# A change to a kernel

A Trainium2 kernel in Tile. Each change is traced through the code before it is run; then its result is given, and at the end why.

## The inputs

The reference program's inputs, by name, type and shape:

~~~text
x: float32 [4, 512, 512]
ctx_2048: float32 [4, 512, 512]
g_xattn: float32 [2]
g_ffn: float32 [2]
L0_xattn_w: float32 [512]
L0_xattn_u: float32 [512]
L0_ffn_w1: float32 [2048, 512]
L0_ffn_w2: float32 [2048, 512]
L0_ffn_w3: float32 [512, 2048]
L1_xattn_wq: float32 [512, 512]
L1_xattn_bq: float32 [512]
L1_xattn_wkv: float32 [1024, 512]
L1_xattn_bkv: float32 [1024]
L1_xattn_wp: float32 [512, 512]
L1_xattn_bp: float32 [512]
L1_ffn_gamma: float32 [512]
L1_ffn_W: float32 [512, 512]
~~~

## The kernel

This version passes the check below.

~~~python
import math
from itertools import islice
from contextlib import ExitStack
import concourse.bass as bass
import concourse.tile as tile
from concourse import mybir
from concourse.masks import make_identity
from concourse._compat import with_exitstack
F32 = mybir.dt.float32
F32R = mybir.dt.float32r
BF16 = mybir.dt.bfloat16
I8 = mybir.dt.int8
I32 = mybir.dt.int32
AF = mybir.ActivationFunctionType
ALU = mybir.AluOpType
AX = mybir.AxisListType
PSUM = bass.MemoryType.PSUM
DRAM = bass.MemoryType.DRAM
P = 128
MAGIC = 12582912.0
LN_EPS = 1e-5
RMS_EPS = 1e-6
NEG_INF = -1e38
@with_exitstack
def kernel_body(
    ctx: ExitStack,
    tc: tile.TileContext,
    x: bass.AP,
    cond: bass.AP,
    g_xattn: bass.AP,
    g_ffn: bass.AP,
    wkv_w: bass.AP,
    wkv_u: bass.AP,
    w1: bass.AP,
    w2: bass.AP,
    w3: bass.AP,
    wq: bass.AP,
    bq: bass.AP,
    wkv: bass.AP,
    bkv: bass.AP,
    wp: bass.AP,
    bp: bass.AP,
    gamma: bass.AP,
    wf: bass.AP,
    out: bass.AP,
):
    nc = tc.nc
    NB, T, D = x.shape
    FF = w1.shape[0]
    NT, NC, NF = T // P, D // P, FF // D
    NH, DH = 16, 32
    NP = NH // 2
    QSCALE = 1.0 / math.sqrt(DH)
    GS = 64
    ROWS = 7
    NG = D // GS
    cp = ctx.enter_context(tc.tile_pool(name="const", bufs=1))
    st = ctx.enter_context(tc.tile_pool(name="state", bufs=4))
    sm = ctx.enter_context(tc.tile_pool(name="small", bufs=4))
    ring = ctx.enter_context(tc.tile_pool(name="ring", bufs=4))
    ff = ctx.enter_context(tc.tile_pool(name="ffn", bufs=2))
    wk = ctx.enter_context(tc.tile_pool(name="wkv", bufs=1))
    psum = {}
    dr = ctx.enter_context(tc.tile_pool(name="scratch", bufs=1, space=DRAM))
    ident = cp.tile([P, P], F32, name="ident")
    make_identity(nc, ident)
    identb = cp.tile([P, P], BF16, name="identb")
    nc.vector.tensor_copy(identb, ident)
    ones = cp.tile([P, P], F32, name="ones")
    nc.gpsimd.memset(ones, 1.0)
    comb = cp.tile([P, 2, DH], F32, name="comb")
    for i in range(2):
        nc.vector.tensor_tensor(
            comb[:, i, :],
            ident[:, 2 * DH * i : 2 * DH * i + DH],
            ident[:, 2 * DH * i + DH : 2 * DH * (i + 1)],
            ALU.add,
        )
    magic = cp.tile([P, 2], F32, name="magic")
    nc.gpsimd.memset(magic[:, 0:1], MAGIC)
    nc.gpsimd.memset(magic[:, 1:2], -MAGIC)
    wqT = cp.tile([P, NC, D], BF16, name="wqT")
    wpT = cp.tile([P, NC, D], BF16, name="wpT")
    wfT = cp.tile([P, NC, D], BF16, name="wfT")
    gates = cp.tile([P, 4], F32, name="gates")
    wc = cp.tile([P, NC], F32, name="wc")
    uc = cp.tile([P, NC], F32, name="uc")
    wcn = cp.tile([P, NC], F32, name="wcn")
    ucn = cp.tile([P, NC], F32, name="ucn")
    bqc = cp.tile([P, NC], F32, name="bqc")
    bp_b = cp.tile([P, D], F32, name="bp_b")
    gamma_b = cp.tile([P, D], F32, name="gamma_b")
    sq = cp.tile([P, NC], F32, name="sq")
    swp_b = cp.tile([P, D], F32, name="swp_b")
    coef = cp.tile([P, 4], F32, name="coef")
    wD = [[dr.tile([P, NC, D], F32, name=f"wD{m}_{f}") for f in range(NF)] for m in range(3)]
    cD = [dr.tile([P, NC, T], F32, name=f"cD{b}") for b in range(NB)]
    kD = [[dr.tile([2, P, T], F32, name=f"kD{b}_{g}") for g in range(NC)] for b in range(NB)]
    vD = [dr.tile([P, NT, D], F32, name=f"vD{b}") for b in range(NB)]
    qD = [[dr.tile([2, P, T], F32, name=f"qD{b}_{g}") for g in range(NC)] for b in range(NB)]
    def psum_tile(name, tag, dtype=F32):
        pool, bufs = psum["now"]
        return pool.tile([P, D], dtype, name=name, tag=tag, bufs=bufs[tag])
    def bank(name, dtype=F32):
        return psum_tile(name, "m", dtype)
    def behind(ins, other):
        tc.add_manual_dep(
            ins.ins,
            other.ins.name,
            mybir.DependencyInfo(
                mybir.DependencyClass.NoSync, mybir.DependencyReason.DATA
            ),
        )
    def blocks(a):
        return a.rearrange("p (c q) -> p c q", q=P)
    def bcast(row):
        return row.unsqueeze(0).to_broadcast([P, row.shape[0]])
    def columns(row):
        return row.rearrange("(c p) -> p c", p=P)
    def rsqrt(v, n):
        half = sm.tile([P, n], I32, name="rs_half", tag="rs_half")
        nc.vector.tensor_scalar(half, v.bitcast(I32), 1, None, ALU.logical_shift_right)
        y = sm.tile([P, n], F32, name="rs_y", tag="rs_y")
        nc.vector.tensor_scalar(
            y.bitcast(I32), half, -1.0, float(0x5F3759DF), ALU.mult, ALU.add
        )
        for _ in range(3):
            t = sm.tile([P, n], F32, name="rs_t", tag="rs_t")
            nc.vector.scalar_tensor_tensor(t, y, -0.5, v, ALU.mult, ALU.mult)
            nc.vector.tensor_tensor(t, t, y, ALU.mult)
            y2 = sm.tile([P, n], F32, name="rs_y", tag="rs_y")
            nc.vector.scalar_tensor_tensor(y2, t, 1.5, y, ALU.add, ALU.mult)
            y = y2
        return y
    def layernorm(xb, rms=False, tiles=range(NT), pinned=False):
        n = len(tiles)
        mv = sm.tile([P, n, 2], F32, name="mv", tag="mv")
        for i, t in enumerate(tiles):
            s6 = sm.tile([P, 6], F32, name="s6", tag="s6")
            stats = nc.vector.bn_stats(s6, xb[:, t, :])
            if pinned:
                tc.keep_in_program_order(stats)
            nc.vector.bn_aggr(mv[:, i, :], s6)
        v = sm.tile([P, n], F32, name="ln_v", tag="ln_v")
        if rms:
            nc.vector.tensor_scalar(v, mv[:, :, 1], LN_EPS, RMS_EPS, ALU.add, ALU.mult)
            nc.vector.tensor_tensor(v, v, mv[:, :, 1], ALU.add)
        else:
            nc.vector.tensor_scalar(v, mv[:, :, 1], LN_EPS, None, ALU.add)
        y = rsqrt(v, n)
        r = sm.tile([P, 2, n], F32, name="ln_r", tag="ln_r", bufs=6)
        nc.vector.tensor_copy(r[:, 0, :], y)
        nc.vector.scalar_tensor_tensor(r[:, 1, :], mv[:, :, 0], -1.0, y, ALU.mult, ALU.mult)
        return {t: (r[:, 0, i : i + 1], r[:, 1, i : i + 1]) for i, t in enumerate(tiles)}
    def centred(dst, xb, r, t):
        nc.scalar.activation(dst, xb[:, t, :], AF.Identity, bias=r[t][1], scale=r[t][0])
    def absmax(dst, src):
        nc.vector.tensor_reduce(dst, src, AX.X, ALU.max, apply_absolute_value=True)
    def quantise(dst, src, rscale, lo, hi=127.0):
        nc.vector.tensor_scalar(src, src, rscale, hi, ALU.mult, ALU.min)
        nc.vector.tensor_scalar(src, src, lo, MAGIC, ALU.max, ALU.add)
        nc.vector.tensor_scalar(dst, src, MAGIC, None, ALU.subtract)
    def int8_scale(s, r, amax):
        nc.vector.tensor_scalar(s, amax, 1.0 / 127.0, 1e-8, ALU.mult, ALU.max)
        nc.vector.reciprocal(r, s)
    def transposed_rows(dst, src, r):
        nc.scalar.activation(src, src, AF.Identity, bias=magic[:, 0:1], scale=r)
        pt = bank("qr_ps")
        for c in range(NC):
            nc.tensor.transpose(pt[:, c * P : (c + 1) * P], src[:, c * P : (c + 1) * P], ident)
        nc.scalar.activation(dst, blocks(pt), AF.Identity, bias=magic[:, 1:2])
    def split(half, src, bias):
        nc.scalar.activation(half[:, 0, :], src, AF.Identity, bias=bias)
        nc.vector.scalar_tensor_tensor(
            half[:, 1, :], src, bias, half[:, 0, :].bitcast(F32), ALU.add, ALU.subtract
        )
    first = {}
    def prepare(pool):
        for i, g in enumerate((g_xattn, g_ffn)):
            nc.sync.dma_start(out=gates[:, 2 * i : 2 * i + 2], in_=bcast(g))
        nc.scalar.activation(gates, gates, AF.Tanh)
        with nc.allow_non_contiguous_dma(reason="a few short vectors, once"):
            nc.sync.dma_start(out=wc, in_=columns(wkv_w))
            nc.sync.dma_start(out=uc, in_=columns(wkv_u))
            nc.sync.dma_start(out=bqc, in_=columns(bq))
        nc.vector.tensor_scalar(bqc, bqc, QSCALE, None, ALU.mult)
        nc.vector.tensor_scalar(wcn, wc, -1.0, None, ALU.mult)
        nc.vector.tensor_scalar(ucn, uc, -1.0, None, ALU.mult)
        yield
        def load(src):
            wn = pool.tile([P, NC, D], F32, name="wn", tag="wn", bufs=2)
            nc.sync.dma_start(out=wn, in_=src.rearrange("(j p) c -> p j c", p=P))
            return wn
        def transposed(src, dst, alternate):
            for c in range(NC):
                pt = bank("wt_ps", BF16)
                for j in range(NC):
                    nc.tensor.transpose(
                        pt[:, j * P : (j + 1) * P], src[:, j, c * P : (c + 1) * P], identb
                    )
                if (c + alternate) % 2:
                    nc.scalar.copy(dst(c), pt)
                else:
                    nc.vector.tensor_copy(dst(c), pt)
        def abs_sum(dst, wn):
            part = sm.tile([P, GS], F32, name="w_part", tag="w_part", bufs=1)
            pieces = wn.rearrange("p j c -> p (j c)").rearrange("p (a c) -> p a c", a=GS)
            nc.vector.tensor_reduce(part, pieces, AX.X, ALU.add, apply_absolute_value=True)
            nc.vector.tensor_reduce(dst, part, AX.X, ALU.add)
        def mean_abs(sums, count):
            tot = bank("tot_ps")[:, 0:1]
            nc.tensor.matmul(tot, lhsT=ones, rhs=sums, start=True, stop=True)
            m = sm.tile([P, 1], F32, name="mean", tag="mean")
            nc.vector.tensor_scalar(m, tot, 1.0 / count, None, ALU.mult)
            return m
        def piece(m, f):
            return (w1, w2)[m][f * D : (f + 1) * D, :] if m < 2 else w3[:, f * D : (f + 1) * D]
        asum = cp.tile([P, 3, NF, NC], F32, name="asum")
        def mean(m):
            s = sm.tile([P, 1], F32, name="asum1", tag="asum1")
            nc.vector.tensor_reduce(
                s, asum[:, m].rearrange("p f j -> p (f j)"), AX.X, ALU.add
            )
            return mean_abs(s, FF * D)
        def magnitudes(m, f, wn, engine):
            if engine is nc.vector:
                nc.vector.tensor_reduce(
                    asum[:, m, f, :], wn, AX.X, ALU.add, apply_absolute_value=True
                )
                return
            sg = pool.tile([P, NC, D], BF16, name="sg", tag="sg")
            for j in range(NC):
                nc.scalar.activation(
                    sg[:, j, :], wn[:, j, :], AF.Abs, accum_out=asum[:, m, f, j : j + 1]
                )
        def signs(m, f):
            if (m, f) in early:
                return early.pop((m, f))
            wn = load(piece(m, f))
            if m == 2 or f == 0:
                magnitudes(m, f, wn, nc.scalar)
            sg = pool.tile([P, NC, D], BF16, name="sg", tag="sg")
            nc.scalar.activation(sg, wn, AF.Sign)
            wT = ring.tile([P, NC, D], F32R, name="wT", tag="w")
            transposed(sg, lambda c: wT[:, c, :], m + f)
            nc.sync.dma_start(out=wD[m][f], in_=wT.bitcast(F32))
            if m == 2 and f == NF - 1:
                nc.vector.tensor_tensor(coef[:, 2:3], mean(2), gates[:, 2:3], ALU.mult)
            return wT
        early = {}
        first["signs"] = signs
        for f in range(1, NF):
            for m in range(2):
                engine = nc.vector if f == 2 and m else nc.scalar
                magnitudes(m, f, load(piece(m, f)), engine)
                yield
        for m in range(2):
            early[m, 0] = signs(m, 0)
            yield
        nc.vector.tensor_scalar(coef[:, 0:1], mean(0), 0.5, None, ALU.mult)
        nc.vector.tensor_tensor(coef[:, 1:2], coef[:, 0:1], mean(1), ALU.mult)
        yield
        for src, dst in ((wq, wqT), (wp, wpT)):
            wn = load(src)
            am = sm.tile([P, NC], F32, name="w_am", tag="w_am")
            absmax(am, wn)
            s = sq if src is wq else cp.tile([P, NC], F32, name="sp")
            r = sm.tile([P, NC], F32, name="w_r", tag="w_r")
            int8_scale(s, r, am)
            wi = pool.tile([P, NC, D], BF16, name="wi", tag="sg")
            for j in range(NC):
                quantise(wi[:, j, :], wn[:, j, :], r[:, j : j + 1], -127.0)
            transposed(wi, lambda c: dst[:, c, :], 0)
            if src is wq:
                nc.vector.tensor_scalar(sq, sq, QSCALE, None, ALU.mult)
            yield
        pb = bank("pb_ps")
        for j in range(NC):
            full = pool.tile([P, P], F32, name="w_full", tag="w_full")
            nc.vector.tensor_copy(full, s[:, j : j + 1].to_broadcast([P, P]))
            nc.tensor.transpose(pb[:, j * P : (j + 1) * P], full, ident)
        nc.vector.tensor_scalar(swp_b, pb, gates[:, 1:2], None, ALU.mult)
        nc.sync.dma_start(out=bp_b, in_=bcast(bp))
        nc.vector.tensor_scalar(bp_b, bp_b, gates[:, 1:2], None, ALU.mult)
        nc.sync.dma_start(out=gamma_b, in_=bcast(gamma))
        yield
        wn = load(wf)
        fsum = cp.tile([P, 1], F32, name="fsum")
        abs_sum(fsum, wn)
        mf = mean_abs(fsum, D * D)
        nc.vector.tensor_scalar(mf, mf, 1e-5, None, ALU.add)
        nc.vector.tensor_scalar(
            coef[:, 3:4], mf, gates[:, 3:4], 1.0 / 127.0, ALU.mult, ALU.mult
        )
        rf = cp.tile([P, 1], F32, name="rf")
        nc.vector.reciprocal(rf, mf)
        wi = pool.tile([P, NC, D], BF16, name="wi", tag="sg")
        for j in range(NC):
            quantise(wi[:, j, :], wn[:, j, :], rf, -1.0, 1.0)
        transposed(wi, lambda c: wfT[:, c, :], 0)
        yield
    class Context:
        def __init__(self, pool):
            self.pool = pool
            self.bkc = pool.tile([P, NC], F32, name="bkc")
            self.bv_b = pool.tile([P, D], F32, name="bv_b")
            self.wkvT = pool.tile([P, NC, 2 * D], F32, name="wkvT")
            self.cT = {}
        def transposed(self, dst, src):
            pt = bank("ct_ps")
            for c in range(NC):
                nc.tensor.transpose(
                    pt[:, c * P : (c + 1) * P], src[:, c * P : (c + 1) * P], ident
                )
            nc.scalar.copy(dst, blocks(pt))
        def load(self, b, cn=None):
            if cn is None:
                cn = self.fetch(cond[b])
            self.cT[b] = cT = self.pool.tile([P, NC, T], F32, name=f"cT{b}", tag="cT")
            for t in range(NT):
                self.transposed(cT[:, :, t * P : (t + 1) * P], cn[:, t, :])
            nc.sync.dma_start(out=cD[b], in_=cT)
        def fetch(self, src, to=None):
            if to is None:
                wn = self.pool.tile([P, NC, D], F32, name="cn", tag="wn", bufs=2)
            else:
                wn = to.tile([P, NC, D], F32, name="wkv_n", tag="w")
            nc.sync.dma_start(out=wn, in_=src.rearrange("(j p) c -> p j c", p=P))
            return wn
        def weights(self):
            wn = [self.fetch(wkv[i * D : (i + 1) * D, :], ring) for i in range(2)]
            with nc.allow_non_contiguous_dma(reason="a short vector, once"):
                nc.sync.dma_start(out=self.bkc, in_=columns(bkv[0:D]))
            nc.sync.dma_start(out=self.bv_b, in_=bcast(bkv[D : 2 * D]))
            yield
            for j in range(2 * NC):
                self.transposed(
                    self.wkvT[:, :, j * P : (j + 1) * P], wn[j // NC][:, j % NC, :]
                )
                if j % 2:
                    yield
        def keys_values(self, b):
            if b not in self.cT:
                self.load(b)
                yield
            cT = self.cT[b]
            for g in range(NC):
                kp = bank("k_ps")
                for c in range(NC):
                    nc.tensor.matmul(
                        kp,
                        lhsT=self.wkvT[:, c, g * P : (g + 1) * P],
                        rhs=cT[:, c, :],
                        start=(c == 0),
                        stop=(c == NC - 1),
                    )
                half = self.pool.tile([P, 2, T], F32R, name="k_half", tag="k_half")
                split(half, kp, self.bkc[:, g : g + 1])
                nc.sync.dma_start(
                    out=kD[b][g].rearrange("i p t -> p i t"), in_=half.bitcast(F32)
                )
                yield
            for t in range(NT):
                vp = bank("v_ps")
                for c in range(NC):
                    nc.tensor.matmul(
                        vp,
                        lhsT=cT[:, c, t * P : (t + 1) * P],
                        rhs=self.wkvT[:, c, D : 2 * D],
                        start=(c == 0),
                        stop=(c == NC - 1),
                    )
                V = self.pool.tile([P, D], F32, name="V", tag="V", bufs=2)
                nc.vector.tensor_tensor(V, vp, self.bv_b, ALU.add)
                nc.sync.dma_start(out=vD[b][:, t, :], in_=V)
                yield
    def load_batch(b):
        xb = st.tile([P, NT, D], F32, name=f"xb{b}", tag="xb")
        nc.sync.dma_start(out=xb, in_=x[b].rearrange("(t p) d -> p t d", p=P))
        return xb
    def wkv_layer(b, xb, cT=None):
        kT = wk.tile([P, NC, T], F32, name=f"wk_k{b}", tag="wk_k")
        r = layernorm(xb, pinned=b > 0)
        for t in range(NT):
            xn = wk.tile([P, D], F32, name="wk_xn", tag="wk_xn")
            centred(xn, xb, r, t)
            pt = bank("wk_ps")
            for c in range(NC):
                nc.tensor.transpose(
                    pt[:, c * P : (c + 1) * P], xn[:, c * P : (c + 1) * P], ident
                )
            nc.scalar.copy(kT[:, :, t * P : (t + 1) * P], blocks(pt))
            yield
        for c in range(NC):
            def row(name):
                if cT is not None and c % 2:
                    return ff.tile([P, T + 1], F32, name=name, tag="ff_a", bufs=3)
                return wk.tile([P, T + 1], F32, name=name, tag=name)
            if cT is not None:
                v = cT[b][:, c, :]
            else:
                v = wk.tile([P, T], F32, name="wk_v", tag="wk_v")
                nc.sync.dma_start(out=v, in_=cD[b][:, c, :])
            k = kT[:, c, :]
            w_c, u_c, w_n, u_n = (a[:, c : c + 1] for a in (wc, uc, wcn, ucn))
            o = row("wk_o")
            nc.gpsimd.memset(o[:, 0:1], NEG_INF)
            nc.vector.tensor_tensor_scan(
                o[:, 1:], w_c.to_broadcast([P, T]), k, NEG_INF, ALU.add, ALU.max
            )
            if cT is not None:
                e = ring.tile([P, 4, T], F32, name="wk_e", tag="w")
            else:
                e = wk.tile([P, 4, T], F32, name="wk_e", tag="wk_e")
            z = row("wk_p")[:, 0:T]
            nc.vector.tensor_tensor(z, k, o[:, 0:T], ALU.subtract)
            for i, (sign, at) in enumerate(((1.0, u_c), (-1.0, w_c), (-1.0, u_n), (1.0, w_n))):
                nc.scalar.activation(e[:, i, :], z, AF.Relu, bias=at, scale=sign)
            nc.scalar.activation(e, e, AF.Exp, scale=-1.0)
            yield
            A, E2, E, A2 = (e[:, i, :] for i in range(4))
            q = row("wk_q")
            p = row("wk_p")
            nc.gpsimd.memset(q[:, 0:1], 0.0)
            nc.gpsimd.memset(p[:, 0:1], 0.0)
            nc.vector.tensor_tensor_scan(q[:, 1:], A2, E2, 0.0, ALU.mult, ALU.add)
            nc.gpsimd.tensor_tensor(E2, E2, v, ALU.mult)
            nc.vector.tensor_tensor_scan(p[:, 1:], A2, E2, 0.0, ALU.mult, ALU.add)
            den = E2
            nc.vector.tensor_tensor(den, A, q[:, 0:T], ALU.mult)
            nc.gpsimd.tensor_tensor(den, den, E, ALU.add)
            for h in range(2):
                half = den[:, h * (T // 2) : (h + 1) * (T // 2)]
                nc.vector.reciprocal(half, half)
            yield
            nc.gpsimd.tensor_tensor(E, E, v, ALU.mult)
            nc.gpsimd.tensor_tensor(A, A, p[:, 0:T], ALU.mult)
            nc.gpsimd.tensor_tensor(A, A, E, ALU.add)
            nc.vector.tensor_tensor(den, A, den, ALU.mult)
            pt = bank("wy_ps")
            for t in range(NT):
                nc.tensor.transpose(
                    pt[:, t * P : (t + 1) * P], den[:, t * P : (t + 1) * P], ident
                )
            xc = xb[:, :, c * P : (c + 1) * P]
            nc.vector.scalar_tensor_tensor(xc, blocks(pt), gates[:, 0:1], xc, ALU.mult, ALU.add)
            yield
    def grouped(a):
        return a.rearrange("p (g c) -> p g c", c=GS)
    def quantised_parts(src, tag, bufs, pool=None):
        s = sm.tile([P, NG], F32, name="qg_s", tag="qg_s")
        absmax(s, grouped(src))
        nc.vector.tensor_scalar(s, s, 1e-5, 1.0 / 127.0, ALU.max, ALU.mult)
        r = sm.tile([P, NG], F32, name="qg_r", tag="qg_r")
        nc.vector.reciprocal(r, s)
        qi = ff.tile([P, D], I8, name="qg_i", tag="qg_i", bufs=1)
        nc.vector.tensor_tensor(
            grouped(qi), grouped(src), r.unsqueeze(2).to_broadcast([P, NG, GS]), ALU.mult
        )
        qb = ff.tile([P, D], BF16, name="qg_b", tag="qg_b", bufs=1)
        nc.scalar.copy(qb, qi)
        nc.gpsimd.tensor_tensor(
            grouped(src), grouped(qb), s.unsqueeze(2).to_broadcast([P, NG, GS]), ALU.mult
        )
        pt = bank("tp_ps")
        for c in range(NC):
            nc.tensor.transpose(pt[:, c * P : (c + 1) * P], src[:, c * P : (c + 1) * P], ident)
        part = (pool or ff).tile([P, 2, D], F32R, name=tag, tag=tag, bufs=bufs)
        nc.scalar.copy(part[:, 0, :], pt)
        nc.vector.tensor_tensor(
            part[:, 1, :], pt, part[:, 0, :].bitcast(F32), ALU.subtract
        )
        return part
    def ffn_layer(xb, pool=None):
        r = layernorm(xb)
        xparts, wT, hparts, acc = {}, {}, {}, {}
        size = NT if pool else NT // 2
        def inputs(t):
            xn = ff.tile([P, D], F32, name="ff_xn", tag="ff_a", bufs=3)
            centred(xn, xb, r, t)
            if t == 3 and pool:
                xparts[t] = quantised_parts(xn, "xp", 1, pool)
            else:
                xparts[t] = quantised_parts(xn, "xp", 3)
        def weights(m, f):
            if pool:
                wT[m, f] = first["signs"](m, f)
            else:
                wT[m, f] = ring.tile([P, NC, D], F32R, name="wT", tag="w")
                nc.sync.dma_start(out=wT[m, f].bitcast(F32), in_=wD[m][f])
        def up(t, f):
            hp = [psum_tile("ff_hp", "hp") for _ in range(2)]
            part = xparts[t]
            for i in range(2):
                for c in range(NC):
                    for n in range(2):
                        nc.tensor.matmul(
                            hp[i],
                            lhsT=part[:, n, c * P : (c + 1) * P],
                            rhs=wT[i, f][:, c, :],
                            start=(c == 0 and n == 0),
                            stop=(c == NC - 1 and n == 1),
                        )
            return hp
        def gate(t, f, hp):
            z = ff.tile([P, D], F32, name="ff_z", tag="ff_a", bufs=3)
            nc.scalar.activation(z, hp[0], AF.Tanh, scale=coef[:, 0:1])
            nc.vector.scalar_tensor_tensor(z, z, 1.0, hp[0], ALU.add, ALU.mult)
            nc.vector.scalar_tensor_tensor(z, hp[1], coef[:, 1:2], z, ALU.mult, ALU.mult)
            hparts[t, f] = quantised_parts(z, "hr", 2)
        def down(t, f):
            if f == 0:
                acc[t] = psum_tile("ff_acc", "acc")
            part = hparts.pop((t, f))
            for c in range(NC):
                for n in range(2):
                    nc.tensor.matmul(
                        acc[t],
                        lhsT=part[:, n, c * P : (c + 1) * P],
                        rhs=wT[2, f][:, c, :],
                        start=(f == 0 and c == 0 and n == 0),
                        stop=(f == NF - 1 and c == NC - 1 and n == 1),
                    )
            if f == NF - 1:
                xt = xb[:, t, :]
                nc.vector.scalar_tensor_tensor(
                    xt, acc.pop(t), coef[:, 2:3], xt, ALU.mult, ALU.add
                )
        units = [
            (size * k + i, f) for k in range(NT // size) for f in range(NF) for i in range(size)
        ]
        for t in range(size):
            inputs(t)
            yield
        weights(0, 0)
        weights(1, 0)
        for n, (t, f) in enumerate(units):
            i = t % size
            if i == min(1, size - 1):
                weights(2, f)
            after = units[n + 1] if n + 1 < len(units) else None
            if after and after[1] != f:
                weights(0, after[1])
            hp = up(t, f)
            if after and after[1] != f:
                weights(1, after[1])
            yield
            gate(t, f, hp)
            if n:
                down(*units[n - 1])
            if size < NT and f in (1, 2) and t == f - 1:
                inputs(t + 2)
            yield
        down(*units[-1])
        yield
    whole = {}
    def attention_layer(b, xb, pool, tiles=range(NT)):
        lo, n = tiles[0] * P, len(tiles) * P
        alone = b == NB - 1
        if b not in whole:
            whole[b] = (
                pool.tile([P, NC, T], BF16, name="at_xqT", tag="at_xqT", bufs=1),
                pool.tile([P, T], F32, name="at_sxb", tag="at_sxb", bufs=1),
                pool.tile([P, NT, D], F32, name="at_o", tag="at_o", bufs=1),
            )
        xqT, sxb, o_all = whole[b]
        def row(name, dtype=F32):
            return pool.tile([P, D], dtype, name=name, tag="at_row", bufs=ROWS)
        for t in tiles:
            if t % 2 == 0:
                r = layernorm(xb, tiles=range(t, t + 2))
            xn = row("at_xn")
            centred(xn, xb, r, t)
            s = sm.tile([P, 2], F32, name="at_s", tag="at_s")
            absmax(s[:, 0:1], xn)
            int8_scale(s[:, 0:1], s[:, 1:2], s[:, 0:1])
            transposed_rows(xqT[:, :, t * P : (t + 1) * P], xn, s[:, 1:2])
            full = pool.tile([P, P], F32, name="at_full", tag="at_full", bufs=1)
            nc.scalar.activation(full, ones, AF.Copy, scale=s[:, 0:1])
            sp = bank("sx_ps")[:, 0:P]
            nc.tensor.transpose(sp, full, ident)
            nc.scalar.copy(sxb[:, t * P : (t + 1) * P], sp)
            yield
        qR, kR, V, PT, sums, made, lanes = {}, {}, {}, {}, {}, {}, {}
        def rows(a):
            return slice(DH * a, DH * (a + 1))
        def project(g):
            qp = bank("q_ps")[:, 0:n]
            for c in range(NC):
                nc.tensor.matmul(
                    qp,
                    lhsT=wqT[:, c, g * P : (g + 1) * P],
                    rhs=xqT[:, c, lo : lo + n],
                    start=(c == 0),
                    stop=(c == NC - 1),
                )
            q = row("at_q")[:, 0:n]
            nc.vector.scalar_tensor_tensor(
                q, qp, sq[:, g : g + 1], sxb[:, lo : lo + n], ALU.mult, ALU.mult
            )
            half = [row("at_half", F32R)[:, 0:n] for _ in range(2)]
            bias = bqc[:, g : g + 1]
            nc.scalar.activation(half[0], q, AF.Identity, bias=bias)
            nc.vector.scalar_tensor_tensor(
                half[1], q, bias, half[0].bitcast(F32), ALU.add, ALU.subtract
            )
            for i in range(2):
                nc.sync.dma_start(out=qD[b][g][i, :, lo : lo + n], in_=half[i].bitcast(F32))
        def stacks(p):
            for of, src, order, tag, cols in (
                (kR, kD, (0, 1, 0, 1), "at_kR", slice(0, T)),
                (qR, qD, (0, 0, 1, 1), "at_qR", slice(lo, lo + n)),
            ):
                of[p] = pool.tile([P, 2, T], F32R, name=tag, tag=tag)[:, :, 0 : cols.stop - cols.start]
                both = src[b][p // 2][:, 64 * (p % 2) : 64 * (p % 2) + 64, cols]
                for a, i in enumerate(order):
                    nc.sync.dma_start(
                        out=of[p][rows(a), :, :].bitcast(F32),
                        in_=both[i].rearrange("(j p) t -> p j t", p=DH),
                    )
        def fetch_values(g):
            V[g] = pool.tile([P, NT, P], F32, name="at_V", tag="at_V")
            nc.sync.dma_start(out=V[g], in_=vD[b][:, :, g * P : (g + 1) * P])
        def in_turn(mm):
            if "turn" in made:
                behind(mm, made["turn"])
            made["turn"] = mm
        units = [(p, h) for p in range(NP) for h in range(len(tiles) // 2)]
        def scores(k, i, t):
            p, h = units[k]
            if k not in sums:
                sums[k] = sm.tile([P, 2, 2], F32, name="at_sum", tag="at_sum")
            at = (2 * h + t) * P
            sp = psum_tile("s_ps", "hp" if alone else "m")
            mm = nc.tensor.matmul(
                sp, lhsT=qR[p][:, i, at : at + P], rhs=kR[p][:, i, :], start=True, stop=True
            )
            in_turn(mm)
            nm = sm.tile([P, 1], F32, name="at_nm", tag="at_nm", bufs=8)
            nc.vector.tensor_reduce(nm, sp, AX.X, ALU.max, negate=True)
            lanes[k, i, t] = row("at_P")
            nc.scalar.activation(
                lanes[k, i, t],
                sp,
                AF.Exp,
                bias=nm,
                accum_out=sums[k][:, t, i : i + 1],
            )
        def turned(k, i, t):
            if k not in PT:
                PT[k] = pool.tile([P, 2, NT, 2 * P], F32, name="at_PT", tag="at_PT")
            w = lanes.pop((k, i, t))
            pt = psum_tile("pt_ps", "acc" if alone else "m")
            for m in range(NT):
                in_turn(
                    nc.tensor.transpose(
                        pt[:, m * P : (m + 1) * P], w[:, m * P : (m + 1) * P], ident
                    )
                )
            dst = PT[k][:, i, :, t * P : (t + 1) * P]
            if alone and i:
                made[k] = nc.vector.tensor_copy(dst, blocks(pt))
            else:
                made[k] = nc.scalar.copy(dst, blocks(pt))
        def values(k):
            p, h = units[k]
            acc = bank("o_ps")[:, 0 : 2 * P]
            for m in range(2):
                for i in range(2):
                    for a in range(2):
                        mm = nc.tensor.matmul(
                            acc[rows(2 * i + a), :],
                            lhsT=V[p // 2][:, 2 * a + m, rows(2 * (p % 2) + i)],
                            rhs=PT[k][:, i, 2 * a + m, :],
                            start=(m == 0),
                            stop=(m == 1),
                        )
                        behind(mm, made[k])
                        in_turn(mm)
            del PT[k]
            os = row("at_os")[:, 0 : 2 * P]
            nc.scalar.copy(os, acc)
            pt = bank("ot_ps")[:, 0:P]
            for t in range(2):
                nc.tensor.matmul(
                    pt[:, t * 64 : (t + 1) * 64],
                    lhsT=os[:, t * P : (t + 1) * P],
                    rhs=comb.rearrange("p i d -> p (i d)"),
                    start=True,
                    stop=True,
                )
            rt = sm.tile([P, 2, 2], F32, name="at_rt", tag="at_rt")
            nc.vector.reciprocal(rt, sums.pop(k))
            at = tiles[0] + 2 * h
            nc.vector.tensor_tensor(
                o_all[:, at : at + 2, p * 64 : p * 64 + 64].rearrange(
                    "p t (i d) -> p t i d", d=DH
                ),
                pt.rearrange("p (t i d) -> p t i d", i=2, d=DH),
                rt.unsqueeze(3).to_broadcast([P, 2, 2, DH]),
                ALU.mult,
            )
        project(0)
        stacks(0)
        fetch_values(0)
        yield
        project(1)
        yield
        for k in range(len(units) + 2):
            for t in range(2):
                for i in range(2):
                    if k < len(units):
                        scores(k, i, t)
                for i in range(2):
                    if 0 < k <= len(units):
                        turned(k - 1, i, t)
                yield
            if k > 1:
                values(k - 2)
            if k < len(units):
                p, h = units[k]
                if h == 0:
                    if p + 1 < NP:
                        stacks(p + 1)
                    if p % 2 and p // 2 + 1 < NC:
                        fetch_values(p // 2 + 1)
                    if p % 2 == 0 and p // 2 + 2 < NC:
                        project(p // 2 + 2)
            yield
        def project_out(t):
            s = sm.tile([P, 2], F32, name="at_s", tag="at_s")
            o = o_all[:, t, :]
            absmax(s[:, 0:1], o)
            int8_scale(s[:, 0:1], s[:, 1:2], s[:, 0:1])
            oqT = pool.tile([P, NC, P], BF16, name="at_oqT", tag="at_oqT")
            transposed_rows(oqT, o, s[:, 1:2])
            pp = bank("p_ps")
            for c in range(NC):
                nc.tensor.matmul(
                    pp, lhsT=oqT[:, c, :], rhs=wpT[:, c, :], start=(c == 0), stop=(c == NC - 1)
                )
            y = row("at_y")
            nc.vector.scalar_tensor_tensor(y, pp, s[:, 0:1], swp_b, ALU.mult, ALU.mult)
            nc.gpsimd.tensor_tensor(y, y, bp_b, ALU.add)
            nc.gpsimd.tensor_tensor(xb[:, t, :], xb[:, t, :], y, ALU.add)
        last = ternary_layer(b, xb, pool, tiles)
        for t in tiles:
            project_out(t)
            yield
            if b == NB - 1 and t > tiles[0]:
                yield from islice(last, 2)
        if b == NB - 1:
            yield from last
    def ternary_layer(b, xb, pool, tiles=range(NT)):
        r = {} if b == NB - 1 else layernorm(xb, rms=True)
        for t in tiles:
            if t not in r:
                r |= layernorm(xb, rms=True, tiles=[t])
            xn = pool.tile([P, D], F32, name="tf_xn", tag="at_row", bufs=ROWS)
            centred(xn, xb, r, t)
            nc.gpsimd.tensor_tensor(xn, xn, gamma_b, ALU.mult)
            s = sm.tile([P, 3], F32, name="tf_s", tag="tf_s")
            absmax(s[:, 0:1], xn)
            nc.vector.tensor_scalar(s[:, 0:1], s[:, 0:1], 1e-5, None, ALU.add)
            nc.vector.reciprocal(s[:, 1:2], s[:, 0:1])
            nc.vector.tensor_scalar(s[:, 1:2], s[:, 1:2], 127.0, None, ALU.mult)
            nc.vector.tensor_tensor(s[:, 2:3], s[:, 0:1], coef[:, 3:4], ALU.mult)
            xT = pool.tile([P, NC, P], BF16, name="tf_xT", tag="at_oqT")
            transposed_rows(xT, xn, s[:, 1:2])
            yield
            fp = bank("f_ps")
            for c in range(NC):
                nc.tensor.matmul(
                    fp, lhsT=xT[:, c, :], rhs=wfT[:, c, :], start=(c == 0), stop=(c == NC - 1)
                )
            xt = xb[:, t, :]
            nc.vector.scalar_tensor_tensor(xt, fp, s[:, 2:3], xt, ALU.mult, ALU.add)
            nc.sync.dma_start(out=out[b, t * P : (t + 1) * P, :], in_=xt)
            yield
    def next_batch(b):
        xs[b] = load_batch(b)
        yield from wkv_layer(b, xs[b])
    def late(make):
        yield from make()
    def place(line):
        k = line["step"]
        for start, end, steps in line["parts"]:
            if k < steps:
                return start + (end - start) * k / steps
            k -= steps
        return end
    def run(until):
        while lines:
            turn = min(lines, key=place)
            if place(turn) > until:
                return
            try:
                next(turn["gen"])
                turn["step"] += 1
            except StopIteration:
                lines.remove(turn)
    lines = []
    def line(gen, *parts):
        lines.append({"gen": gen, "parts": parts, "step": 0})
    xs = {}
    with (
        tc.tile_pool(name="boot", bufs=1) as boot,
        tc.tile_pool(name="boot_ps", bufs=1, space=PSUM) as boot_ps,
    ):
        psum["now"] = boot_ps, {"m": 2, "hp": 2, "acc": 4}
        context = Context(boot)
        xs[0] = load_batch(0)
        prep = prepare(boot)
        cn = context.fetch(cond[0])
        wkvs = context.weights()
        next(prep)
        next(wkvs)
        first_wkv = wkv_layer(0, xs[0], context.cT)
        for _ in range(NT):
            next(first_wkv)
        context.load(0, cn)
        line(wkvs, (-0.3, -0.22, 4))
        line(first_wkv, (-0.32, -0.09, 12))
        line(prep, (-0.31, -0.1, 6), (-0.08, -0.02, 3), (0.3, 0.95, 7))
        for b, start, end in ((0, -0.2, -0.02), (1, 0.0, 0.3), (2, 0.3, 0.6), (3, 0.6, 0.9)):
            line(context.keys_values(b), (start, end, 9))
        line(late(lambda: ffn_layer(xs[0], boot)), (0.0, 0.97, 37))
        line(next_batch(1), (0.1, 0.52, 16))
        line(next_batch(2), (0.52, 0.95, 16))
        line(next_batch(3), (1.1, 1.8, 16))
        run(0.98)
    ps = ctx.enter_context(tc.tile_pool(name="ps", bufs=1, space=PSUM))
    psum["now"] = ps, {"m": 4, "hp": 2, "acc": 2}
    at = ctx.enter_context(tc.tile_pool(name="att", bufs=2))
    for b in range(NB):
        if b:
            line(late(lambda b=b: ffn_layer(xs[b])), (b, b + 1.0, 35))
        line(
            late(lambda b=b: attention_layer(b, xs[b], at)),
            (b + 1.0 if b == 0 else b + 0.75, b + 1.0, 2),
            (b + 1.0, b + 1.1, 4),
            (b + 1.1, b + 2.08, 54),
            (b + 2.08, b + 2.28, 4),
        )
        if b < NB - 1:
            line(late(lambda b=b: ternary_layer(b, xs[b], at)), (b + 2.3, b + 2.6, 8))
    run(NB + 9)
_INS = [
    "x",
    "ctx_2048",
    "g_xattn",
    "g_ffn",
    "L0_xattn_w",
    "L0_xattn_u",
    "L0_ffn_w1",
    "L0_ffn_w2",
    "L0_ffn_w3",
    "L1_xattn_wq",
    "L1_xattn_bq",
    "L1_xattn_wkv",
    "L1_xattn_bkv",
    "L1_xattn_wp",
    "L1_xattn_bp",
    "L1_ffn_gamma",
    "L1_ffn_W",
]
def kernel(**inputs):
    import numpy as _np
    import concourse.bacc as _bacc
    from concourse.bass_utils import run_bass_kernel_spmd as _run
    nc = _bacc.Bacc("TRN2", target_bir_lowering=False, num_devices=1)
    arrays, args = {}, []
    for name in _INS:
        a = _np.ascontiguousarray(inputs[name])
        arrays[f"in_{name}_dram"] = a
        args.append(
            nc.dram_tensor(
                f"in_{name}_dram", a.shape, mybir.dt.from_np(a.dtype), kind="ExternalInput"
            ).ap()
        )
    shape = arrays["in_x_dram"].shape
    args.append(nc.dram_tensor("out_0_dram", shape, F32, kind="ExternalOutput").ap())
    with tile.TileContext(nc) as tc:
        kernel_body(tc, *args)
    r = _run(nc, [arrays], core_ids=[0])
    return r.results[0]["out_0_dram"]
~~~

## The check

Each version is built for the chip and then run in the instruction-level simulator with its race detector on. The run must end, and the outputs must be finite and agree with the reference within bounds. A version can fail by a data race, a semaphore race, a deadlock, NaN or inf, wrong values, a read of memory that it has not written, or a refusal by the build. The simulator fills memory that was never written with NaN and refuses most reads of bytes that still belong to an earlier tile. Tile gives a tile its slot at its first write; tiles of one tag take their slots in the order in which the code first writes them, while other ready work may be reordered; a deadlock over slots is found when the kernel is built. The race detector takes semaphore waits and drains, with what follows from them, as order. Queue order serves between TensorE's matmuls and transposes, except in the row-tile case below; on another engine it does not order a compute instruction's write after an earlier compute instruction's read, whatever the distance. It also counts as data races, when nothing orders them, two engines on one PSUM bank and 32-partition quadrant, reads included; two matmuls from different row tiles of one tiling mode into one bank and quadrant; and two Pool instructions in which different Q7 cores both read or both write the same 16 partitions, the cores being counted from each operand's start partition. A wait on an engine's compute instruction covers its earlier compute instructions. Most reads of SBUF or PSUM bytes last written under another tensor's name are refused, padding included.

## Change 1, to the kernel above

~~~diff
--- before.py
+++ after.py
@@ -556,7 +556,7 @@
     whole = {}
     def attention_layer(b, xb, pool, tiles=range(NT)):
         lo, n = tiles[0] * P, len(tiles) * P
-        alone = b == NB - 1
+        alone = tiles[0] > 0
         if b not in whole:
             whole[b] = (
                 pool.tile([P, NC, T], BF16, name="at_xqT", tag="at_xqT", bufs=1),
@@ -835,15 +835,30 @@
     for b in range(NB):
         if b:
             line(late(lambda b=b: ffn_layer(xs[b])), (b, b + 1.0, 35))
-        line(
-            late(lambda b=b: attention_layer(b, xs[b], at)),
-            (b + 1.0 if b == 0 else b + 0.75, b + 1.0, 2),
-            (b + 1.0, b + 1.1, 4),
-            (b + 1.1, b + 2.08, 54),
-            (b + 2.08, b + 2.28, 4),
-        )
         if b < NB - 1:
-            line(late(lambda b=b: ternary_layer(b, xs[b], at)), (b + 2.3, b + 2.6, 8))
+            end = b + (1.78 if b == NB - 2 else 2.08)
+            line(
+                late(lambda b=b: attention_layer(b, xs[b], at)),
+                (b + 1.0 if b == 0 else b + 0.75, b + 1.0, 2),
+                (b + 1.0, b + 1.06, 4),
+                (b + 1.06, end, 54),
+                (end, end + 0.2, 4),
+            )
+        else:
+            line(
+                late(lambda b=b: attention_layer(b, xs[b], at, range(0, 2))),
+                (b + 0.6, b + 0.66, 4),
+                (b + 0.66, b + 1.08, 30),
+                (b + 1.08, b + 1.2, 6),
+            )
+            line(
+                late(lambda b=b: attention_layer(b, xs[b], at, range(2, 4))),
+                (b + 1.0, b + 1.04, 4),
+                (b + 1.04, b + 1.6, 30),
+                (b + 1.6, b + 1.8, 6),
+            )
+        if b < NB - 1:
+            line(late(lambda b=b: ternary_layer(b, xs[b], at)), (end + 0.22, end + 0.52, 8))
     run(NB + 9)
 _INS = [
     "x",
~~~

### Trace

1. Hunks, in order.
   - `alone = tiles[0] > 0`: chooses the PSUM tags in `scores` and `turned` ("hp"/"acc" or "m") and the engine of one copy. A call starting at tile 0 now uses "m".
   - Attention lines of b = 0..2: `end` is b+2.08, or 3.78 for b = 2. The second part shrinks to (b+1.0, b+1.06), so the main part starts earlier.
   - Batch 3: two attention lines, tiles 0-1 from 3.6 and tiles 2-3 from 4.0. They share `whole[3]` (`at_xqT`, `at_sxb`, `at_o`, each bufs=1).
   - The ternary lines of b = 0..2 move to end+0.22. No new tiles, no shape change in the helpers.

2. Sizes. The lines' step counts give NB=4, NT=4, NC=4, NF=4: the ffn of 2+32+1 = 35 steps agrees, and full attention is 4+2+(16+2)*3+4 = 64, which agrees with 2+4+54+4. A half call has 8 units: 2 tile steps, `project(0)`, `project(1)`, (8+2)*3 = 30 loop steps, 2 `project_out` and 4 ternary steps, so 4+30+6 agrees.

3. Do tiles 0-1 of batch 3 have their FFN result by 3.6? `ffn_layer(xs[3])` has size 2. `down(1, 3)` follows the gate of unit 8, step 2+16+1 = 19, place 3+19/35 = 3.543. That is traced before 3.6. Tiles 2-3 end at step 34, place 3.971, before 4.0. The ordering of the xb accesses holds.

4. Could `alone` collide with the FFN's "hp" and "acc" banks? The first half has `alone` False and uses "m" while the FFN runs. The second starts at 4.0, after the FFN's last `down`. Budget is 4+2+2 = 8 banks, unchanged. No growth here.

5. `at_xqT` and `at_sxb` have one slot. Batch 2 last reads them in `project(3)`, issued at p=4-2=2, h=0, that is k=4: place 3.06+14*0.72/54 = 3.247. Batch 3 first writes `xqT` at 3.6. Closed by `if p % 2 == 0 and p // 2 + 2 < NC`.

6. `at_o` also has one slot: `pool.tile([P, NT, D], F32, name="at_o", tag="at_o", bufs=1)`. Its first write is the last `nc.vector.tensor_tensor(o_all[...], pt..., rt...)` of `values(0)`. Its last use for batch 2 is `project_out(3)`: `absmax(s[:, 0:1], o)` and `transposed_rows(oqT, o, ...)`. Is the new first write traced after that?
   - Batch 2: `project_out(t)` is step 60+t, place 3.78+0.05t: 3.78, 3.83, 3.88, 3.93.
   - Batch 3, first half: `values(j)` runs in the third piece of k=j+2, step 4+3(j+2)+2, local index 8+3j in a part of spacing 0.42/30 = 0.014. Places: values(0) 3.772, values(1) 3.814, values(2) 3.856, values(3) 3.898, values(4) 3.94.
   So four `values` calls of batch 3 are traced before `project_out(3)` of batch 2.

7. Is early tracing harmful alone? The new `at_o` cannot take its slot until every access of the old one, `project_out(3)` included, is finished. Other ready work may pass the waiting write, so a late write by itself need not stop anything. The question is what the waiting work holds.

8. Held by each waiting `values(j)`: `pt = bank("ot_ps")[:, 0:P]`, tag "m", written by the two `comb` matmuls and read only by the waiting tensor_tensor; and `rt`, tag `at_rt`, 4 slots. The `acc` bank is free after `nc.scalar.copy(os, acc)`, `os` after the matmuls, and `sums` after the reciprocal. So each call pins one "m" bank and one `at_rt`.

9. Counting "m" with `{"m": 4, "hp": 2, "acc": 2}`:
   - values(0) at 3.772: 1 pinned, 3 free.
   - values(1) at 3.814: 2 pinned.
   - values(2) at 3.856: 3 pinned, one free. `project_out(2)` at 3.88 can still go through: `qr_ps` is released by its activation before `p_ps` needs a bank.
   - values(3) at 3.898: `o_ps` takes the last bank, frees it after the copy to `os`, then `ot_ps` takes it. 4 pinned, none free.
   - `project_out(3)` at 3.93: `transposed_rows` calls `bank("qr_ps")`, tag "m", no slot.
   First writes within a tag keep code order, so `qr_ps` of `project_out(3)` cannot be written ahead of the `ot_ps` of values(3), and none of the four pinned banks is released without `at_o`.

10. Can the cycle be escaped? All four pinned tiles wait for the `o_all` write; that waits for batch 2's `at_o` slot; that waits for `nc.scalar.activation(src, src, ...)` and the transposes of `o_all[:, 3, :]` in `project_out(3)`; the transposes need an "m" bank. Could the tiles traced between 3.898 and 3.93 release one? They request "m" themselves and release none of the pinned ones. Could a different tag serve? `bank` always passes "m". The cycle is closed on every schedule.

11. Comparison with the earlier numbers: the old values(0) lay at b+1.1+8*0.98/54 = b+1.245, after `project_out(3)` of the previous batch at b+1.23. So the old plan never pinned a bank this way. The new plan for b=1: values(0) at 2.06+8*1.02/54 = 2.211, `project_out(3)` of batch 0 at 2.23, values(1) at 2.268: one bank pinned, three left. For b=2: values(0) 3.167, values(1) 3.207, values(2) 3.247, against 3.23: two pinned, two left. Since the `m` users shown (`transposed_rows`, `p_ps`, `tp_ps`, `s_ps`, `pt_ps`) need one bank at a time to drain, these overlaps slow but do not lock.

12. Remaining places. The two halves of batch 3 share `whole[3]`, created once by `if b not in whole`; each half writes its own columns of `xqT` and `sxb` and its own rows of `o_all`, and reads only those through `lo : lo + n` and `tiles`. `qD` columns are likewise disjoint. In `project`, n=256 gives 256-column operands, and `stacks` slices the tile to `cols`, whose bytes the DMAs write. The reads `qR[p][:, i, at : at + P]` have at = t*128 < 256. No unwritten read there.

13. Weighing. One certain fault: a slot cycle between `at_o` (one slot) and "m" (four banks), met while the kernel is built, before any simulation. Nothing else found precedes it. The forecast is that the build reports a deadlock over slots in the overlap of batch 2's output projection with batch 3's first half.

Verdict before the run: it deadlocks (chance of passing: 4 in 100).

### Result

The version deadlocked.

~~~text
DeadlockException: Deadlock detected!
Tile at_V_10240 (needed by I-10241, InstDMACopy from kernel.py::623) is waiting for a slot of tag 'at_V' (without tag= or offset=, a tile's tag is its name) of pool 'att' (bufs=2); all of that tag's slots are held by at_V_9397, at_V_9882.
Tile at_P_10042 (needed by I-10043, InstActivation from kernel.py::642) is waiting for a slot of tag 'at_row' of pool 'att' (bufs=7); all of that tag's slots are held by at_P_10000, at_P_10006, at_P_10012, at_P_10018, at_P_10036, at_P_9974, at_P_9980.
Tile at_kR_10374 (needed by I-10375, InstDMACopy from kernel.py::617) is waiting for a slot of tag 'at_kR' (without tag= or offset=, a tile's tag is its name) of pool 'att' (bufs=2); all of that tag's slots are held by at_kR_10085, at_kR_10230.
Tile at_qR_10379 (needed by I-10380, InstDMACopy from kernel.py::617) is waiting for a slot of tag 'at_qR' (without tag= or offset=, a tile's tag is its name) of pool 'att' (bufs=2); all of that tag's slots are held by at_qR_10090, at_qR_10235.
Tile wT_10823 (needed by I-10824, InstDMACopy from kernel.py::490) is waiting for a slot of tag 'w' of pool 'ring' (bufs=4); all of that tag's slots are held by wT_10044, wT_10444, wT_10446, wT_10466.
Tile ff_z_10738 (needed by I-10739, InstActivation from kernel.py::507) is waiting for a slot of tag 'ff_a' of pool 'ffn' (bufs=3); all of that tag's slots are held by ff_z_10159, ff_z_10327, ff_z_10547.
Tile ff_hp_10825 (needed by I-10827, InstMatmult from kernel.py::497) is waiting for a slot of tag 'hp' of pool 'ps' (bufs=2); all of that tag's slots are held by ff_hp_10649, ff_hp_10650.
If the tiles on a line above must be live at the same time, raise bufs= for their tag or give some of them another tag.
  line 898, in kernel: with tile.TileContext(nc) as tc:
~~~

## Why change 1 failed

Another version passed the same check. Against the failing version:

~~~diff
--- before.py
+++ after.py
@@ -836,7 +836,7 @@
         if b:
             line(late(lambda b=b: ffn_layer(xs[b])), (b, b + 1.0, 35))
         if b < NB - 1:
-            end = b + (1.78 if b == NB - 2 else 2.08)
+            end = b + (1.68 if b == NB - 2 else 2.08)
             line(
                 late(lambda b=b: attention_layer(b, xs[b], at)),
                 (b + 1.0 if b == 0 else b + 0.75, b + 1.0, 2),
@@ -848,13 +848,13 @@
             line(
                 late(lambda b=b: attention_layer(b, xs[b], at, range(0, 2))),
                 (b + 0.6, b + 0.66, 4),
-                (b + 0.66, b + 1.08, 30),
-                (b + 1.08, b + 1.2, 6),
+                (b + 0.69, b + 1.05, 30),
+                (b + 1.05, b + 1.2, 6),
             )
             line(
                 late(lambda b=b: attention_layer(b, xs[b], at, range(2, 4))),
-                (b + 1.0, b + 1.04, 4),
-                (b + 1.04, b + 1.6, 30),
+                (b + 1.0, b + 1.05, 4),
+                (b + 1.06, b + 1.6, 30),
                 (b + 1.6, b + 1.8, 6),
             )
         if b < NB - 1:
~~~

The main loops of two attention lines overlap on the seven `at_row` slots. Batch 2's loop runs to 3.78 and batch 3's first half starts its loop at 3.66. Each line keeps four score lanes between steps, because `scores(k, i, t)` precedes `turned(k - 1, i, t)`. Together they need eight.

Recounting tile ids fits the message. `at_P_9974`/`9980` are batch 2's k=15, t=0; `10000`/`10006` batch 3's k=0, t=0; `10012`/`10018` k=15, t=1; `10036` and the waiting `10042` batch 3's k=0, t=1.

The lanes are freed by `turned`, whose `pt_ps` comes later in tag "m". Before it stands batch 2's `values(13)` (place 3.687; `turned(15, ...)` 3.70). Its `ot_ps` matmul reads `os = row("at_os")`, which is behind `at_P_10042` in `at_row`. This return path is likely, since the message has no "m" line. The deciding rule, first writes of one tag in code order, is the check's.

The repair ends batch 2's loop at 3.68 and starts batch 3's at 3.69. It also separates the halves (4.05, 4.06). This cures the fault rather than silencing the check. The kernel before the change was protected by parts ending at b+2.08 and starting at b+1.1 of the next batch.

On a chip. The build stops while the instructions are being ordered, so no program exists and nothing reaches a chip.

The trace in hindsight. A deadlock was reached by a wrong cause. Step 13, "One certain fault: a slot cycle between `at_o` (one slot) and "m"", is not the stall met: the message names seven held `at_row` slots and no `at_o`. The stall, at place 3.674, precedes batch 3's `values(0)` at 3.772. It lies in the loop overlap 3.66 to 3.78, not "the overlap of batch 2's output projection".

Steps 4 and 12 never counted `at_row`. The other printed places recount correctly. Whether the four pinned banks of steps 9 and 10 would lock alone is not run. In the passing version only `values(0)` and `values(1)`, at 3.786 and 3.822, precede `project_out(3)` at 3.83, so two banks are pinned and that pattern does not arise.

To carry over. When a schedule change makes two software-pipelined loops overlap, add up the live tiles of both for every shared tag, here four lanes each against seven `at_row` slots. Then follow tag order to see whether the releasing instruction stands behind the waiting one.
